# A change to a kernel

A Trainium2 kernel in raw Bass. Each change is traced through the code before it is run; then its result is given, and at the end why.

## The inputs

From the reference program:

~~~python
kernel_name = 'mk_prb_d1_jaxref_r8_a4a056'
~~~

The reference program's inputs, by name, type and shape:

~~~text
L0_attn_residual: float32 [32, 256, 128]
L0_attn_W_Q: float32 [16, 128, 64]
L0_attn_W_K: float32 [16, 128, 64]
L0_attn_W_V: float32 [16, 128, 64]
L0_attn_W_O: float32 [1024, 128]
L0_attn_b_Q: float32 [16, 64]
L0_attn_b_K: float32 [16, 64]
L0_attn_b_V: float32 [16, 64]
L0_attn_b_O: float32 [128]
L0_ffn_Wq: float32 [128, 128]
L0_ffn_routers: float32 [255, 128]
L0_ffn_leaf_keys: float32 [256, 128]
L0_ffn_leaf_values: float32 [256, 128]
L0_ffn_Wout_w: float32 [128, 128]
L0_ffn_Wout_b: float32 [128]
~~~

## The kernel

This version passes the check below. Parts that the changes do not touch are left out, as marked.

~~~python
import concourse.bass as bass
from concourse import mybir
from contextlib import ExitStack
def attention_and_tree_ffn(nc, x, wq_t, wk_t, wv, wo, bq_t, bk_t, bv, bo, ffn_wq, routers_t,
                           leaf_values_t, wout_t, wout_b, out):
    f32 = mybir.dt.float32
    f32r = mybir.dt.float32r
    ALU = mybir.AluOpType
    ACT = mybir.ActivationFunctionType
    BATCH, SEQ, DM = x.shape
    DH, HEADS, _ = wq_t.shape
    P = 128
    QT = SEQ // P
    PAIRS = HEADS // 2
    E = HEADS * DH
    NODES = routers_t.shape[1]
    LEAVES = NODES + 1
    DEPTH = LEAVES.bit_length() - 1
    LC = LEAVES // P
    SCALE = float(DH) ** -0.5
    EPS = 1e-5
    BLOCKS = 3 * P
    MASKED = -3.0e38
    VH = 512
    VQ = QT * E // VH
    PBUF = 4
    SLOTS = BATCH * PAIRS
    LOOP = 2 * PAIRS
    FIRST, START = -PAIRS, PAIRS
    TURNS = (SLOTS - START) // LOOP
    END = START + TURNS * LOOP
    T_LAG, V_LAG, O_LAG = 2, 4, 5
    SUM_SLOT = O_LAG - 1
    LAST = SLOTS + SUM_SLOT + 1
    TWOS = PAIRS // 2
    x_v = x.rearrange("b (t p) m -> b p t m", p=P)
    out_v = out.rearrange("b (t p) m -> b p t m", p=P)
    with ExitStack() as ctx:
        def sb(name, shape, dt=f32):
            return ctx.enter_context(nc.sbuf_tensor(name, shape, dt))
        def bank(name):
            return ctx.enter_context(nc.psum_tensor(name, [P, 512], f32))
        def sem(name):
            return ctx.enter_context(nc.semaphore(name))
        wqt = sb("wqt", [DH, HEADS, DM])
        wkt = sb("wkt", [DH, HEADS, DM])
        wv_f = sb("wv_f", [DM, E])
        wo_f = sb("wo_f", [P, PAIRS, DM])
        bqt = sb("bqt", [DH, HEADS])
        bkt = sb("bkt", [DH, HEADS])
        bv_b = sb("bv_b", [P, E])
        bo_b = sb("bo_b", [P, DM])
        wb_b = sb("wb_b", [P, DM])
        fwq = sb("fwq", [DM, DM])
        rt = sb("rt", [DM, LEAVES])
        lvt = sb("lvt", [DM, LEAVES])
        wot = sb("wot", [DM, DM])
        a_f = sb("a_f", [DM, HEADS, DM])
        a_hi = sb("a_hi", [DM, HEADS, DM], f32r)
        a_lo = sb("a_lo", [DM, HEADS, DM], f32r)
        wv_hi = sb("wv_hi", [DM, E], f32r)
        wv_lo = sb("wv_lo", [DM, E], f32r)
        rw_f = sb("rw_f", [DM, LEAVES])
        rw_hi = sb("rw_hi", [DM, LEAVES], f32r)
        rw_lo = sb("rw_lo", [DM, LEAVES], f32r)
        wo_hi = sb("wo_hi", [P, PAIRS, DM], f32r)
        wo_lo = sb("wo_lo", [P, PAIRS, DM], f32r)
        lw = sb("lw", [P, LC, DM])
        qbias = sb("qbias", [DM, HEADS])
        kbias_f = sb("kbias_f", [DM, HEADS])
        bqbk = sb("bqbk", [DH, HEADS])
        bqbk_sum = sb("bqbk_sum", [P, QT, HEADS])
        out_bias = sb("out_bias", [P, DM])
        ident = sb("ident", [P, P])
        ones = sb("ones", [P, P])
        mask = sb("mask", [P, BLOCKS])
# ... lines 77 to 82 left out
        eps = sb("eps", [P, QT])
# ... lines 84 to 86 left out
        xt_hi = [sb(f"xt_hi{i}", [DM, SEQ], f32r) for i in range(2)]
        xt_lo = [sb(f"xt_lo{i}", [DM, SEQ], f32r) for i in range(2)]
# ... lines 89 to 91 left out
        v_sb = [sb(f"v_sb{i}", [P, QT, E]) for i in range(2)]
# ... lines 93 to 110 left out
        ps_t = bank("ps_t")
        ps_o = bank("ps_o")
        ps_w = bank("ps_w")
        ps_x = bank("ps_x")
        loaded_qk = sem("loaded_qk")
        loaded_rest = sem("loaded_rest")
        const_set = sem("const_set")
        ident_made = sem("ident_made")
        mask_made = sem("mask_made")
        a_made = sem("a_made")
        a_kept = sem("a_kept")
        small_made = sem("small_made")
        rw_made = sem("rw_made")
        lw_made = sem("lw_made")
        lw_kept = sem("lw_kept")
        bqbk_made = sem("bqbk_made")
        setup_copied = sem("setup_copied")
        wo_made = sem("wo_made")
        setup_act = sem("setup_act")
        setup_dve = sem("setup_dve")
        waits_over = sem("waits_over")
        x_in = [sem("x_in0"), sem("x_in1")]
        stored = [sem("stored0"), sem("stored1")]
# ... lines 134 to 143 left out
        row_kept = sem("row_kept")
        row_scaled = sem("row_scaled")
        v_done = sem("v_done")
        v_kept = sem("v_kept")
        logits_done = sem("logits_done")
        tanh_made = sem("tanh_made")
# ... lines 150 to 176 left out
        def wait(eng, s, n, turn, per_turn):
            if n > 0:
                eng.wait_ge(s, count(n, turn, per_turn))
        def run(eng, slot):
            for g in range(FIRST, START):
                slot(g, None)
            with eng.Fori(0, TURNS) as turn:
                for g in range(START, START + LOOP):
                    slot(g, turn)
            for g in range(END, LAST + 1):
                slot(g, None)
        def is_pair(g):
            return 0 <= g < SLOTS
        def is_row(b):
            return 0 <= b < BATCH
        block = ctx.enter_context(nc.Block())
        @block.sync
        def _(sp):
            def load(dst, src, s):
                sp.dma_start(dst, src).then_inc(s, 16)
            def load_x(b, turn):
                wait(sp, res_made, b - 1, turn, 2)
                row = b if turn is None else turn * 2 + b
                sp.dma_start(xin[b % 2][:], x_v[bass.ds(row, 1)].rearrange("b p t m -> (b p) t m"))\
                    .then_inc(x_in[b % 2], 16)
            def store(b, turn):
                wait(sp, out_made, b + 1, turn, 2)
                row = b if turn is None else turn * 2 + b
                sp.dma_start(out_v[bass.ds(row, 1)].rearrange("b p t m -> (b p) t m"), res[b % 2][:])\
                    .then_inc(stored[b % 2], 16)
            load_x(0, None)
            load(wqt[:], wq_t, loaded_qk)
            load(wkt[:], wk_t, loaded_qk)
            load(bqt[:], bq_t, loaded_qk)
            load(bkt[:], bk_t, loaded_qk)
            load(wv_f[:].rearrange("m (h d) -> m h d", h=HEADS), wv.rearrange("h m d -> m h d"), loaded_rest)
            load(fwq[:], ffn_wq, loaded_rest)
            load(rt[:, 0:NODES], routers_t, loaded_rest)
            load(bv_b[:], bv.rearrange("h d -> (h d)")[None, :].to_broadcast([P, E]), loaded_rest)
            load_x(1, None)
            load(lvt[:], leaf_values_t, loaded_rest)
            load(wot[:], wout_t, loaded_rest)
            load(wo_f[:], wo.rearrange("(c p) m -> p c m", p=P), loaded_rest)
            load(bo_b[:], bo[None, :].to_broadcast([P, DM]), loaded_rest)
            load(wb_b[:], wout_b[None, :].to_broadcast([P, DM]), loaded_rest)
            load_x(2, None)
            turns = (BATCH - 4) // 2
            with sp.Fori(0, turns) as turn:
                for b in range(2):
                    load_x(b + 3, turn)
                    store(b, turn)
            for b in range(2 * turns, BATCH):
                if b + 3 < BATCH:
                    load_x(b + 3, None)
                store(b, None)
            for i in range(2):
                sp.wait_ge(stored[i], 16 * BATCH // 2)
        LOADS_QK, LOADS_REST = 4 * 16, 9 * 16
        a_banks = [ps_s[0], ps_s[1], ps_p[0], ps_p[1]]
        AH = 512 // DM
        @block.tensor
        def _(pe):
            def split_product(dst, lhs_hi, lhs_lo, rhs_hi, rhs_lo):
                nc.tensor.matmul(dst, lhs_hi, rhs_hi, start=True, stop=False)
                nc.tensor.matmul(dst, lhs_hi, rhs_lo, start=False, stop=False)
                return nc.tensor.matmul(dst, lhs_lo, rhs_hi, start=False, stop=True)
            pe.wait_ge(loaded_qk, LOADS_QK)
            for n, b in enumerate(a_banks):
                for h in range(AH * n, AH * n + AH):
                    last = nc.tensor.matmul(b[:, (h % AH) * DM:(h % AH + 1) * DM], wqt[:, h, :], wkt[:, h, :],
                                            start=True, stop=True)
                last.then_inc(a_made, 1)
            for h in range(HEADS):
                nc.tensor.matmul(ps_o[:, h:h + 1], wkt[:, h, :], bqt[:, h:h + 1], start=True, stop=True)
                nc.tensor.matmul(ps_o[:, HEADS + h:HEADS + h + 1], wqt[:, h, :], bkt[:, h:h + 1],
                                 start=True, stop=True)
            pe.wait_ge(const_set, 2)
            pe.wait_ge(bqbk_made, 1)
            nc.tensor.matmul(ps_o[:, 2 * HEADS:3 * HEADS], ones[0:DH, :], bqbk[:], start=True, stop=True)\
                .then_inc(small_made, 1)
            pe.wait_ge(loaded_rest, LOADS_REST)
            nc.tensor.matmul(ps_x[:, 0:LEAVES], fwq[:], rt[:], start=True, stop=True).then_inc(rw_made, 1)
            for c in range(LC):
                last = nc.tensor.matmul(ps_t[:, c * DM:(c + 1) * DM], lvt[:, c * P:(c + 1) * P], wot[:],
                                        start=True, stop=True)
            last.then_inc(lw_made, 1)
            pe.wait_ge(ident_made, 1)
            def transpose_probabilities(g, turn):
                wait(pe, p_scaled, g + 1, turn, LOOP)
                for h in range(2):
# ... lines 267 to 271 left out
            def scores(g, turn):
                wait(pe, t_split, g + 1, turn, LOOP)
                i, b = g % 2, g // PAIRS % 2
                if g == 0:
                    pe.wait_ge(a_kept, 4)
                for h in range(2):
                    wait(pe, exp_done[h], g, turn, LOOP)
                    nc.tensor.matmul(ps_s[h][:, 0:P], t_sb[i][:, h, 0:P], xt_f[b][:, 0:P], start=True, stop=True)
                    split_product(ps_s[h][:, P:BLOCKS], t_hi[i][:, h, :], t_lo[i][:, h, :],
                                  xt_hi[b][:], xt_lo[b][:]).then_inc(s_done[h], 1)
            def project(g, turn):
                b, n = g // PAIRS, g % PAIRS
                if n == 0:
                    wait(pe, xt_split, b + 1, turn, 2)
                if g == 0:
                    pe.wait_ge(lw_kept, 1)
                wait(pe, t_kept, g, turn, LOOP)
                for h in range(2):
                    last = split_product(ps_t[:, h * SEQ:(h + 1) * SEQ],
# ... lines 291 to 293 left out
            def attend(g, turn):
                b, n = g // PAIRS, g % PAIRS
                if n == 0:
                    wait(pe, v_kept, VQ * (b + 1), turn, 2 * VQ)
                if g == 0:
                    pe.wait_ge(setup_copied, 5)
                for h in range(2):
                    wait(pe, pt_kept[h], g + 2, turn, LOOP)
                wait(pe, at_split, g // 2, turn, LOOP // 2)
# ... lines 303 to 312 left out
            def project_out(g, turn):
                b, n, i = g // PAIRS, g % PAIRS, g // 2 % 2
                wait(pe, at_rounded, g // 2 + 1, turn, LOOP // 2)
                if g == 0:
                    pe.wait_ge(wo_made, 1)
                if n == 0:
                    wait(pe, out_made, b, turn, 2)
                for k, (w, at) in enumerate(((wo_hi, at_hi), (wo_lo, at_hi), (wo_hi, at_lo))):
# ... lines 321 to 327 left out
            def transpose_out(b, turn):
                wait(pe, sum_kept, b + 1, turn, 2)
                for t in range(QT):
                    last = nc.tensor.transpose(ps_w[:, t * DM:(t + 1) * DM], sum_t[:, t * P:(t + 1) * P], ident[:])
                last.then_inc(out_done, 1)
            def gate_logits(b, turn):
                wait(pe, v_kept, VQ * (b + 1), turn, 2 * VQ)
                for t in range(QT):
                    q = slice(t * P, (t + 1) * P)
                    last = split_product(ps_x[:, t * LEAVES:(t + 1) * LEAVES], xt_hi[b % 2][:, q],
                                         xt_lo[b % 2][:, q], rw_hi[:], rw_lo[:])
                last.then_inc(logits_done, 1)
            def transpose_leaves(b, turn):
                wait(pe, leaf_made, b + 1, turn, 2)
                wait(pe, tanh_made, min(b + 2, BATCH), turn, 2)
                for c in range(LC):
                    for t in range(QT):
# ... lines 345 to 347 left out
            def leaves_out(b, turn):
                wait(pe, leaft_kept, b + 1, turn, 2)
                for c in range(LC):
                    last = nc.tensor.matmul(ps_w[:, 0:SEQ], lw[:, c, :], leaf_t[:, c, :], start=False, stop=False,
                                            skip_group_check=True)
                last.then_inc(leaves_done, 1)
            def transpose_x(b, turn):
                wait(pe, xn_made, b + 1, turn, 2)
                wait(pe, leaft_kept, b - 1, turn, 2)
                if b == 0:
                    pe.wait_ge(setup_act, 1)
                for t in range(QT):
                    last = nc.tensor.transpose(ps_x[:, t * P:(t + 1) * P], xn[:, t, :], ident[:])
                last.then_inc(xt_done, 1)
            def row_bias(b, turn):
                wait(pe, xt_split, b + 1, turn, 2)
                if b == 0:
                    pe.wait_ge(setup_dve, 1)
                for t in range(QT):
                    last = nc.tensor.matmul(ps_x[:, t * HEADS:(t + 1) * HEADS], xt_f[b % 2][:, t * P:(t + 1) * P],
                                            kbias_f[:], start=True, stop=True)
                last.then_inc(row_done, 1)
            def values(b, j, turn):
                wait(pe, row_kept, b + 1, turn, 2)
                wait(pe, v_kept, VQ * b + j, turn, 2 * VQ)
                t, c = j // (E // VH), j % (E // VH)
                q = slice(t * P, (t + 1) * P)
                split_product(ps_x[:], xt_hi[b % 2][:, q], xt_lo[b % 2][:, q], wv_hi[:, c * VH:(c + 1) * VH],
                              wv_lo[:, c * VH:(c + 1) * VH]).then_inc(v_done, 1)
            def slot(g, turn):
                b, n = g // PAIRS, g % PAIRS
# ... lines 379 to 389 left out
                    transpose_x(b + 1, turn)
                if n == 3 and is_row(b + 1):
                    row_bias(b + 1, turn)
                if n >= 4 and is_row(b + 1):
                    values(b + 1, n - 4, turn)
                if (g - V_LAG) % 2 == 0 and is_pair(g - V_LAG):
                    attend(g - V_LAG, turn)
                if (g - O_LAG) % 2 == 0 and is_pair(g - O_LAG):
                    project_out(g - O_LAG, turn)
                if n == 2 and is_row(b - 1):
                    leaves_out(b - 1, turn)
                if n == SUM_SLOT and is_row(b - 1):
                    transpose_out(b - 1, turn)
            run(pe, slot)
        @block.vector
        def _(dve):
            V = nc.vector
            V.memset(rt[:, NODES:LEAVES], 0.0)
            V.memset(ones[:], 1.0).then_inc(const_set, 1)
            dve.wait_ge(loaded_qk, LOADS_QK)
            V.tensor_tensor(bqbk[:], bqt[:], bkt[:], ALU.mult).then_inc(bqbk_made, 1)
            for n, b in enumerate(a_banks):
                h = slice(AH * n, AH * n + AH)
                dve.wait_ge(a_made, n + 1)
                V.tensor_copy(a_f[:, h, :].rearrange("p h m -> p (h m)"), b[:]).then_inc(a_kept, 1)
                dve.wait_ge(a_kept, n + 1)
                V.tensor_copy(a_hi[:, h, :], a_f[:, h, :]).then_inc(setup_copied, 1)
                dve.wait_ge(setup_copied, n + 1)
                V.tensor_tensor(a_lo[:, h, :], a_f[:, h, :], a_hi[:, h, :].bitcast(f32), ALU.subtract)
            dve.wait_ge(small_made, 1)
            V.tensor_copy(qbias[:], ps_o[:, 0:HEADS])
            for t in range(QT):
                V.tensor_copy(bqbk_sum[:, t, :], ps_o[:, 2 * HEADS:3 * HEADS])
            V.tensor_copy(kbias_f[:], ps_o[:, HEADS:2 * HEADS]).then_inc(setup_copied, 1)
            dve.wait_ge(loaded_rest, LOADS_REST)
            V.tensor_tensor(out_bias[:], bo_b[:], wb_b[:], ALU.add)
            V.tensor_copy(wv_hi[:], wv_f[:]).then_inc(setup_copied, 1)
            dve.wait_ge(setup_copied, 6)
            V.tensor_tensor(wv_lo[:], wv_f[:], wv_hi[:].bitcast(f32), ALU.subtract)
            dve.wait_ge(setup_act, 1)
            V.tensor_copy(rw_hi[:], rw_f[:]).then_inc(setup_copied, 1)
            dve.wait_ge(setup_copied, 7)
            V.tensor_tensor(rw_lo[:], rw_f[:], rw_hi[:].bitcast(f32), ALU.subtract).then_inc(setup_dve, 1)
            V.tensor_copy(wo_hi[:], wo_f[:]).then_inc(setup_copied, 1)
            dve.wait_ge(setup_copied, 8)
            V.tensor_tensor(wo_lo[:], wo_f[:], wo_hi[:].bitcast(f32), ALU.subtract).then_inc(wo_made, 1)
            dve.wait_ge(mask_made, 1)
            def keep_transposed(g, turn):
                wait(dve, pt_done[0], g + 1, turn, LOOP)
                wait(dve, pv_done, g // 2 - 1, turn, LOOP // 2)
                V.tensor_copy(pt_sb[g % PBUF][:, 0, :], ps_p[0][:, 0:BLOCKS]).then_inc(pt_kept[0], 1)
# ... lines 441 to 500 left out
            def keep_xt(b, turn):
                i = b % 2
                wait(dve, xt_done, b + 1, turn, 2)
                wait(dve, s_done[1], PAIRS * (b - 1), turn, LOOP)
                V.tensor_copy(xt_f[i][:], ps_x[:, 0:SEQ]).then_inc(xt_kept, 1)
                wait(dve, xt_kept, 2 * b + 1, turn, 4)
                V.tensor_copy(xt_hi[i][:], xt_f[i][:]).then_inc(xt_kept, 1)
                wait(dve, xt_kept, 2 * b + 2, turn, 4)
                V.tensor_tensor(xt_lo[i][:], xt_f[i][:], xt_hi[i][:].bitcast(f32), ALU.subtract)\
                    .then_inc(xt_split, 1)
            def keep_row_bias(b, turn):
                i = b % 2
                wait(dve, row_done, b + 1, turn, 2)
                if b >= 2:
                    wait(dve, shift_made, 2 * PAIRS * (b - 1), turn, 2 * LOOP)
                V.tensor_tensor(row_b[:], ps_x[:, 0:QT * HEADS].rearrange("p (t h) -> p t h", t=QT),
                                bqbk_sum[:], ALU.add).then_inc(row_kept, 1)
                wait(dve, row_kept, b + 1, turn, 2)
                V.tensor_scalar(row_bs[:], row_b[:], SCALE, None, ALU.mult).then_inc(row_scaled, 1)
                wait(dve, row_scaled, 2 * b + 1, turn, 4)
                V.scalar_tensor_tensor(row_d[i][:], row_b[:], -SCALE, row_bs[:], ALU.mult, ALU.add)\
                    .then_inc(row_scaled, 1)
            def keep_values(b, j, turn):
                t, c = j // (E // VH), j % (E // VH)
                wait(dve, v_done, VQ * b + j + 1, turn, 2 * VQ)
                wait(dve, pv_done, TWOS * (b - 1), turn, 2 * TWOS)
                V.tensor_tensor(v_sb[b % 2][:, t, c * VH:(c + 1) * VH], ps_x[:], bv_b[:, c * VH:(c + 1) * VH],
                                ALU.add).then_inc(v_kept, 1)
            def split_attended(g, turn):
                i = g // 2 % 2
                wait(dve, at_rounded, g // 2 + 1, turn, LOOP // 2)
                wait(dve, wo_done, g // 2 - 1, turn, LOOP // 2)
                V.tensor_tensor(at_lo[i][:].rearrange("p j q -> p (j q)"), ps_o[:],
                                at_hi[i][:].bitcast(f32).rearrange("p j q -> p (j q)"), ALU.subtract)\
                    .then_inc(at_split, 1)
# ... lines 536 to 540 left out
            def slot(g, turn):
# ... lines 542 to 561 left out
                    keep_xt(b + 1, turn)
                if n == 3 and is_row(b + 1):
                    keep_row_bias(b + 1, turn)
                if n >= 4 and is_row(b + 1):
                    keep_values(b + 1, n - 4, turn)
            run(dve, slot)
        @block.scalar
        def _(act):
            A = nc.scalar
            act.wait_ge(rw_made, 1)
            A.activation(rw_f[:], ps_x[:, 0:LEAVES], ACT.Copy).then_inc(setup_act, 1)
            act.wait_ge(lw_made, 1)
            A.activation(lw[:].rearrange("p c m -> p (c m)"), ps_t[:, 0:LC * DM], ACT.Copy,
                         scale=float(0.5 ** DEPTH)).then_inc(lw_kept, 1)
            act.wait_ge(setup_copied, 5)
            def keep_transposed(g, h, turn):
                wait(act, pt_done[h], g + 1, turn, LOOP)
                wait(act, pv_done, g // 2 - 1, turn, LOOP // 2)
                A.activation(pt_sb[g % PBUF][:, h, :], ps_p[h][:, 0:BLOCKS], ACT.Copy).then_inc(pt_kept[h], 1)
            def exponentials(g, turn):
                i = g % 2
                wait(act, pt_done[1], g - PBUF + 1, turn, LOOP)
                wait(act, inv_made, g - 1, turn, LOOP)
                for h in range(2):
                    act.wait_ge(shift_made, count(2 * g + h + 1, turn, 2 * LOOP))
# ... lines 587 to 608 left out
            def gates(b, turn):
                wait(act, logits_done, b + 1, turn, 2)
                wait(act, branch_made, b, turn, 2)
                A.activation(th[:].rearrange("p t n -> p (t n)"), ps_x[:], ACT.Tanh, scale=0.5)\
                    .then_inc(tanh_made, 1)
            def keep_leaves(b, turn):
                wait(act, leaft_done, b + 1, turn, 2)
                wait(act, leaves_done, b, turn, 2)
                A.activation(leaf_t[:].rearrange("p c q -> p (c q)"), ps_x[:], ACT.Copy).then_inc(leaft_kept, 1)
# ... lines 618 to 630 left out
                    gates(b, turn)
                if n == 1 and is_row(b - 1):
                    keep_leaves(b - 1, turn)
            run(act, slot)
        @block.gpsimd
        def _(pool):
            G = nc.gpsimd
            G.memset(ident[:], 0.0)
            G.memset(minus_half[:], -0.5)
            G.memset(eps[:], EPS)
            G.memset(mask[:], 0.0).then_inc(const_set, 1)
            pool.wait_ge(const_set, 2)
            G.affine_select(out=ident[:], in_=ident[:], compare_op=ALU.not_equal, fill=1.0, base=0,
                            pattern=[[-1, P]], channel_multiplier=1).then_inc(ident_made, 1)
            G.affine_select(out=mask[:, 0:P], in_=mask[:, 0:P], compare_op=ALU.is_ge, fill=MASKED, base=0,
                            pattern=[[-1, P]], channel_multiplier=1)
            G.affine_select(out=mask[:, 2 * P:3 * P], in_=mask[:, 2 * P:3 * P], compare_op=ALU.is_ge,
                            fill=MASKED, base=0, pattern=[[-1, P]], channel_multiplier=1).then_inc(mask_made, 1)
            pool.wait_ge(setup_dve, 1)
            def scale_probabilities(g, turn):
                wait(pool, inv_made, g + 1, turn, LOOP)
                p, r = p_sb[g % PBUF], inv[g % 2]
                for t, (lo, hi) in enumerate(((0, P), (P, BLOCKS))):
                    last = G.tensor_tensor(p[:, :, lo:hi], p[:, :, lo:hi],
                                           r[:, :, t:t + 1].to_broadcast([P, 2, hi - lo]), ALU.mult)
                last.then_inc(p_scaled, 1)
            def reciprocal_deviation(b, turn):
                wait(pool, stats_made, b + 1, turn, 2)
                wait(pool, xn_made, b, turn, 2)
                G.tensor_tensor(var_eps[:], mv[:, :, 1], eps[:], ALU.add).then_inc(var_made, 1)
                wait(pool, var_made, b + 1, turn, 2)
                G.tensor_tensor(rstd[:], var_eps[:], minus_half[:], ALU.pow).then_inc(rstd_made, 1)
# ... lines 663 to 667 left out
            def tree_levels(b, levels, turn):
                for level in levels:
                    n = 2 ** level
                    if level == 1:
                        wait(pool, branch_made, b + 1, turn, 2)
                        parent = branch[:, :, 0, :]
                        wait(pool, leaft_done, b, turn, 2)
                    else:
                        parent = prob[level % 2][:, :, 0:n]
                        pool.wait_ge(level_made, count((DEPTH - 2) * b + level - 1, turn, 2 * (DEPTH - 2)))
                    last = G.tensor_tensor(
                        prob[(level + 1) % 2][:, :, 0:2 * n].rearrange("p t (n c) -> p t n c", c=2),
                        parent[:, :, :, None].to_broadcast([P, QT, n, 2]),
                        branch[:, :, n - 1:2 * n - 1, :], ALU.mult)
                    if level < DEPTH - 1:
                        last.then_inc(level_made, 1)
                    else:
                        last.then_inc(leaf_made, 1)
            def residual(b, turn):
                wait(pool, x_in[b % 2], 16 * (b // 2 + 1), turn, 16)
                wait(pool, xn_made, b + 1, turn, 2)
                wait(pool, stored[b % 2], 16 * (b // 2), turn, 16)
                G.tensor_tensor(res[b % 2][:], xin[b % 2][:],
                                out_bias[:, None, :].to_broadcast([P, QT, DM]), ALU.add).then_inc(res_made, 1)
            def slot(g, turn):
                b, n = g // PAIRS, g % PAIRS
# ... lines 694 to 700 left out
                    tree_levels(b, range(1, 5), turn)
                if n == 3 and is_row(b):
                    tree_levels(b, range(5, DEPTH), turn)
                if n == 7 and is_row(b + 1):
                    residual(b + 1, turn)
            run(pool, slot)
def kernel(**inputs):
    import numpy as np
    import concourse.bacc as bacc
    from concourse.bass_utils import run_bass_kernel_spmd
    def given(name):
        return np.asarray(inputs[name])
    laid_out = {
        "x": given("L0_attn_residual"),
        "wq_t": given("L0_attn_W_Q").transpose(2, 0, 1),
        "wk_t": given("L0_attn_W_K").transpose(2, 0, 1),
        "wv": given("L0_attn_W_V"),
        "wo": given("L0_attn_W_O"),
        "bq_t": given("L0_attn_b_Q").T,
        "bk_t": given("L0_attn_b_K").T,
        "bv": given("L0_attn_b_V"),
        "bo": given("L0_attn_b_O"),
        "ffn_wq": given("L0_ffn_Wq"),
# ... lines 724 to 730 left out
    for name, a in laid_out.items():
        a = np.ascontiguousarray(a)
        arrays[f"in_{name}"] = a
        args.append(nc.dram_tensor(f"in_{name}", a.shape, mybir.dt.from_np(a.dtype), kind="ExternalInput").ap())
    out = nc.dram_tensor("out", laid_out["x"].shape, mybir.dt.float32, kind="ExternalOutput").ap()
# ... lines 736 to 739 left out
~~~

## The check

Each version is built for the chip and then run in the instruction-level simulator with its race detector on. The run must end, and the outputs must be finite and agree with the reference within bounds. A version can fail by a data race, a semaphore race, a deadlock, NaN or inf, wrong values, a read of memory that it has not written, or a refusal by the build. The simulator fills memory that was never written with NaN and refuses most reads of bytes that still belong to an earlier tile. The race detector takes semaphore waits and drains, with what follows from them, as order. Queue order serves between TensorE's matmuls and transposes, except in the row-tile case below; on another engine it does not order a compute instruction's write after an earlier compute instruction's read, whatever the distance. It also counts as data races, when nothing orders them, two engines on one PSUM bank and 32-partition quadrant, reads included; two matmuls from different row tiles of one tiling mode into one bank and quadrant; and two Pool instructions in which different Q7 cores both read or both write the same 16 partitions, the cores being counted from each operand's start partition. A wait on an engine's compute instruction covers its earlier compute instructions. Most reads of SBUF or PSUM bytes last written under another tensor's name are refused, padding included.

## Change 1, to the kernel above

~~~diff
--- before.py
+++ after.py
@@ -8,7 +8,7 @@
     ALU = mybir.AluOpType
     ACT = mybir.ActivationFunctionType
     BATCH, SEQ, DM = x.shape
-    DH, HEADS, _ = wq_t.shape
+    HEADS, _, DH = wv.shape
     P = 128
     QT = SEQ // P
     PAIRS = HEADS // 2
@@ -26,7 +26,7 @@
     PBUF = 4
     SLOTS = BATCH * PAIRS
     LOOP = 2 * PAIRS
-    FIRST, START = -PAIRS, PAIRS
+    FIRST, START = -2, PAIRS
     TURNS = (SLOTS - START) // LOOP
     END = START + TURNS * LOOP
     T_LAG, V_LAG, O_LAG = 2, 4, 5
@@ -42,12 +42,12 @@
             return ctx.enter_context(nc.psum_tensor(name, [P, 512], f32))
         def sem(name):
             return ctx.enter_context(nc.semaphore(name))
-        wqt = sb("wqt", [DH, HEADS, DM])
-        wkt = sb("wkt", [DH, HEADS, DM])
+        wqt = sb("wqt", [P, PAIRS, DM])
+        wkt = sb("wkt", [P, PAIRS, DM])
         wv_f = sb("wv_f", [DM, E])
         wo_f = sb("wo_f", [P, PAIRS, DM])
-        bqt = sb("bqt", [DH, HEADS])
-        bkt = sb("bkt", [DH, HEADS])
+        bqt = sb("bqt", [P, PAIRS])
+        bkt = sb("bkt", [P, PAIRS])
         bv_b = sb("bv_b", [P, E])
         bo_b = sb("bo_b", [P, DM])
         wb_b = sb("wb_b", [P, DM])
@@ -55,12 +55,10 @@
         rt = sb("rt", [DM, LEAVES])
         lvt = sb("lvt", [DM, LEAVES])
         wot = sb("wot", [DM, DM])
-        a_f = sb("a_f", [DM, HEADS, DM])
         a_hi = sb("a_hi", [DM, HEADS, DM], f32r)
         a_lo = sb("a_lo", [DM, HEADS, DM], f32r)
         wv_hi = sb("wv_hi", [DM, E], f32r)
         wv_lo = sb("wv_lo", [DM, E], f32r)
-        rw_f = sb("rw_f", [DM, LEAVES])
         rw_hi = sb("rw_hi", [DM, LEAVES], f32r)
         rw_lo = sb("rw_lo", [DM, LEAVES], f32r)
         wo_hi = sb("wo_hi", [P, PAIRS, DM], f32r)
@@ -68,7 +66,7 @@
         lw = sb("lw", [P, LC, DM])
         qbias = sb("qbias", [DM, HEADS])
         kbias_f = sb("kbias_f", [DM, HEADS])
-        bqbk = sb("bqbk", [DH, HEADS])
+        by_head = sb("by_head", [P, 3, PAIRS, 2])
         bqbk_sum = sb("bqbk_sum", [P, QT, HEADS])
         out_bias = sb("out_bias", [P, DM])
         ident = sb("ident", [P, P])
@@ -112,22 +110,32 @@
         ps_o = bank("ps_o")
         ps_w = bank("ps_w")
         ps_x = bank("ps_x")
-        loaded_qk = sem("loaded_qk")
-        loaded_rest = sem("loaded_rest")
+        loaded_qk = [sem("loaded_qk0"), sem("loaded_qk1")]
+        loaded_biases = sem("loaded_biases")
+        loaded_ffn = sem("loaded_ffn")
+        loaded_v = sem("loaded_v")
+        loaded_leaves = sem("loaded_leaves")
+        loaded_out = sem("loaded_out")
         const_set = sem("const_set")
+        zeros_set = sem("zeros_set")
         ident_made = sem("ident_made")
         mask_made = sem("mask_made")
+        by_head_made = sem("by_head_made")
         a_made = sem("a_made")
-        a_kept = sem("a_kept")
-        small_made = sem("small_made")
+        a_rounded = sem("a_rounded")
+        a_split = sem("a_split")
+        biases_made = sem("biases_made")
+        biases_kept = sem("biases_kept")
         rw_made = sem("rw_made")
+        rw_rounded = sem("rw_rounded")
+        rw_split = sem("rw_split")
+        wv_rounded = sem("wv_rounded")
+        wv_split = sem("wv_split")
+        wo_rounded = sem("wo_rounded")
+        wo_split = sem("wo_split")
         lw_made = sem("lw_made")
         lw_kept = sem("lw_kept")
-        bqbk_made = sem("bqbk_made")
-        setup_copied = sem("setup_copied")
-        wo_made = sem("wo_made")
-        setup_act = sem("setup_act")
-        setup_dve = sem("setup_dve")
+        out_bias_made = sem("out_bias_made")
         waits_over = sem("waits_over")
         x_in = [sem("x_in0"), sem("x_in1")]
         stored = [sem("stored0"), sem("stored1")]
@@ -205,20 +213,22 @@
                 sp.dma_start(out_v[bass.ds(row, 1)].rearrange("b p t m -> (b p) t m"), res[b % 2][:])\
                     .then_inc(stored[b % 2], 16)
             load_x(0, None)
-            load(wqt[:], wq_t, loaded_qk)
-            load(wkt[:], wk_t, loaded_qk)
-            load(bqt[:], bq_t, loaded_qk)
-            load(bkt[:], bk_t, loaded_qk)
-            load(wv_f[:].rearrange("m (h d) -> m h d", h=HEADS), wv.rearrange("h m d -> m h d"), loaded_rest)
-            load(fwq[:], ffn_wq, loaded_rest)
-            load(rt[:, 0:NODES], routers_t, loaded_rest)
-            load(bv_b[:], bv.rearrange("h d -> (h d)")[None, :].to_broadcast([P, E]), loaded_rest)
+            load(bqt[:], bq_t, loaded_biases)
+            load(bkt[:], bk_t, loaded_biases)
+            for i in range(2):
+                half = slice(i * PAIRS // 2, (i + 1) * PAIRS // 2)
+                load(wqt[:, half, :], wq_t[:, half, :], loaded_qk[i])
+                load(wkt[:, half, :], wk_t[:, half, :], loaded_qk[i])
+            load(fwq[:], ffn_wq, loaded_ffn)
+            load(rt[:, 0:NODES], routers_t, loaded_ffn)
+            load(wv_f[:].rearrange("m (h d) -> m h d", h=HEADS), wv.rearrange("h m d -> m h d"), loaded_v)
+            load(bv_b[:], bv.rearrange("h d -> (h d)")[None, :].to_broadcast([P, E]), loaded_v)
             load_x(1, None)
-            load(lvt[:], leaf_values_t, loaded_rest)
-            load(wot[:], wout_t, loaded_rest)
-            load(wo_f[:], wo.rearrange("(c p) m -> p c m", p=P), loaded_rest)
-            load(bo_b[:], bo[None, :].to_broadcast([P, DM]), loaded_rest)
-            load(wb_b[:], wout_b[None, :].to_broadcast([P, DM]), loaded_rest)
+            load(lvt[:], leaf_values_t, loaded_leaves)
+            load(wot[:], wout_t, loaded_leaves)
+            load(wo_f[:], wo.rearrange("(c p) m -> p c m", p=P), loaded_out)
+            load(bo_b[:], bo[None, :].to_broadcast([P, DM]), loaded_out)
+            load(wb_b[:], wout_b[None, :].to_broadcast([P, DM]), loaded_out)
             load_x(2, None)
             turns = (BATCH - 4) // 2
             with sp.Fori(0, turns) as turn:
@@ -231,36 +241,42 @@
                 store(b, None)
             for i in range(2):
                 sp.wait_ge(stored[i], 16 * BATCH // 2)
-        LOADS_QK, LOADS_REST = 4 * 16, 9 * 16
         a_banks = [ps_s[0], ps_s[1], ps_p[0], ps_p[1]]
         AH = 512 // DM
+        def v_bank(b):
+            return ps_w if b == 0 else ps_x
         @block.tensor
         def _(pe):
             def split_product(dst, lhs_hi, lhs_lo, rhs_hi, rhs_lo):
                 nc.tensor.matmul(dst, lhs_hi, rhs_hi, start=True, stop=False)
                 nc.tensor.matmul(dst, lhs_hi, rhs_lo, start=False, stop=False)
                 return nc.tensor.matmul(dst, lhs_lo, rhs_hi, start=False, stop=True)
-            pe.wait_ge(loaded_qk, LOADS_QK)
-            for n, b in enumerate(a_banks):
+            def make_a(n):
+                pe.wait_ge(loaded_qk[n // 2], 2 * 16)
                 for h in range(AH * n, AH * n + AH):
-                    last = nc.tensor.matmul(b[:, (h % AH) * DM:(h % AH + 1) * DM], wqt[:, h, :], wkt[:, h, :],
+                    d = slice(h % 2 * DH, (h % 2 + 1) * DH)
+                    last = nc.tensor.matmul(a_banks[n][:, (h % AH) * DM:(h % AH + 1) * DM],
+                                            wqt[d, h // 2, :], wkt[d, h // 2, :], start=True, stop=True)
+                last.then_inc(a_made, 1)
+            def make_biases():
+                pe.wait_ge(by_head_made, 1)
+                for k, w in ((0, wkt), (1, wqt)):
+                    for n in range(PAIRS):
+                        nc.tensor.matmul(ps_o[:, k * HEADS + 2 * n:k * HEADS + 2 * n + 2], w[:, n, :],
+                                         by_head[:, k, n, :], start=True, stop=True)
+                nc.tensor.matmul(ps_o[:, 2 * HEADS:3 * HEADS], ones[:], by_head[:, 2, :, :]
+                                 .rearrange("p n h -> p (n h)"), start=True, stop=True).then_inc(biases_made, 1)
+            def make_rw():
+                pe.wait_ge(const_set, 1)
+                pe.wait_ge(loaded_ffn, 2 * 16)
+                nc.tensor.matmul(ps_w[:, 0:LEAVES], fwq[:], rt[:], start=True, stop=True).then_inc(rw_made, 1)
+            def make_lw():
+                pe.wait_ge(loaded_leaves, 2 * 16)
+                pe.wait_ge(tanh_made, 1)
+                for c in range(LC):
+                    last = nc.tensor.matmul(ps_x[:, c * DM:(c + 1) * DM], lvt[:, c * P:(c + 1) * P], wot[:],
                                             start=True, stop=True)
-                last.then_inc(a_made, 1)
-            for h in range(HEADS):
-                nc.tensor.matmul(ps_o[:, h:h + 1], wkt[:, h, :], bqt[:, h:h + 1], start=True, stop=True)
-                nc.tensor.matmul(ps_o[:, HEADS + h:HEADS + h + 1], wqt[:, h, :], bkt[:, h:h + 1],
-                                 start=True, stop=True)
-            pe.wait_ge(const_set, 2)
-            pe.wait_ge(bqbk_made, 1)
-            nc.tensor.matmul(ps_o[:, 2 * HEADS:3 * HEADS], ones[0:DH, :], bqbk[:], start=True, stop=True)\
-                .then_inc(small_made, 1)
-            pe.wait_ge(loaded_rest, LOADS_REST)
-            nc.tensor.matmul(ps_x[:, 0:LEAVES], fwq[:], rt[:], start=True, stop=True).then_inc(rw_made, 1)
-            for c in range(LC):
-                last = nc.tensor.matmul(ps_t[:, c * DM:(c + 1) * DM], lvt[:, c * P:(c + 1) * P], wot[:],
-                                        start=True, stop=True)
-            last.then_inc(lw_made, 1)
-            pe.wait_ge(ident_made, 1)
+                last.then_inc(lw_made, 1)
             def transpose_probabilities(g, turn):
                 wait(pe, p_scaled, g + 1, turn, LOOP)
                 for h in range(2):
@@ -272,8 +288,6 @@
             def scores(g, turn):
                 wait(pe, t_split, g + 1, turn, LOOP)
                 i, b = g % 2, g // PAIRS % 2
-                if g == 0:
-                    pe.wait_ge(a_kept, 4)
                 for h in range(2):
                     wait(pe, exp_done[h], g, turn, LOOP)
                     nc.tensor.matmul(ps_s[h][:, 0:P], t_sb[i][:, h, 0:P], xt_f[b][:, 0:P], start=True, stop=True)
@@ -283,8 +297,8 @@
                 b, n = g // PAIRS, g % PAIRS
                 if n == 0:
                     wait(pe, xt_split, b + 1, turn, 2)
-                if g == 0:
-                    pe.wait_ge(lw_kept, 1)
+                if b == 0 and n % 2 == 0:
+                    pe.wait_ge(a_split, n // 2 + 1)
                 wait(pe, t_kept, g, turn, LOOP)
                 for h in range(2):
                     last = split_product(ps_t[:, h * SEQ:(h + 1) * SEQ],
@@ -295,8 +309,6 @@
                 b, n = g // PAIRS, g % PAIRS
                 if n == 0:
                     wait(pe, v_kept, VQ * (b + 1), turn, 2 * VQ)
-                if g == 0:
-                    pe.wait_ge(setup_copied, 5)
                 for h in range(2):
                     wait(pe, pt_kept[h], g + 2, turn, LOOP)
                 wait(pe, at_split, g // 2, turn, LOOP // 2)
@@ -314,7 +326,7 @@
                 b, n, i = g // PAIRS, g % PAIRS, g // 2 % 2
                 wait(pe, at_rounded, g // 2 + 1, turn, LOOP // 2)
                 if g == 0:
-                    pe.wait_ge(wo_made, 1)
+                    pe.wait_ge(wo_split, 1)
                 if n == 0:
                     wait(pe, out_made, b, turn, 2)
                 for k, (w, at) in enumerate(((wo_hi, at_hi), (wo_lo, at_hi), (wo_hi, at_lo))):
@@ -331,7 +343,11 @@
                     last = nc.tensor.transpose(ps_w[:, t * DM:(t + 1) * DM], sum_t[:, t * P:(t + 1) * P], ident[:])
                 last.then_inc(out_done, 1)
             def gate_logits(b, turn):
-                wait(pe, v_kept, VQ * (b + 1), turn, 2 * VQ)
+                if b == 0:
+                    pe.wait_ge(rw_split, 1)
+                    pe.wait_ge(row_kept, 1)
+                else:
+                    wait(pe, v_kept, VQ * (b + 1), turn, 2 * VQ)
                 for t in range(QT):
                     q = slice(t * P, (t + 1) * P)
                     last = split_product(ps_x[:, t * LEAVES:(t + 1) * LEAVES], xt_hi[b % 2][:, q],
@@ -354,15 +370,15 @@
             def transpose_x(b, turn):
                 wait(pe, xn_made, b + 1, turn, 2)
                 wait(pe, leaft_kept, b - 1, turn, 2)
-                if b == 0:
-                    pe.wait_ge(setup_act, 1)
+                if b == 1:
+                    pe.wait_ge(lw_kept, 1)
                 for t in range(QT):
                     last = nc.tensor.transpose(ps_x[:, t * P:(t + 1) * P], xn[:, t, :], ident[:])
                 last.then_inc(xt_done, 1)
             def row_bias(b, turn):
                 wait(pe, xt_split, b + 1, turn, 2)
                 if b == 0:
-                    pe.wait_ge(setup_dve, 1)
+                    pe.wait_ge(biases_kept, 1)
                 for t in range(QT):
                     last = nc.tensor.matmul(ps_x[:, t * HEADS:(t + 1) * HEADS], xt_f[b % 2][:, t * P:(t + 1) * P],
                                             kbias_f[:], start=True, stop=True)
@@ -372,7 +388,9 @@
                 wait(pe, v_kept, VQ * b + j, turn, 2 * VQ)
                 t, c = j // (E // VH), j % (E // VH)
                 q = slice(t * P, (t + 1) * P)
-                split_product(ps_x[:], xt_hi[b % 2][:, q], xt_lo[b % 2][:, q], wv_hi[:, c * VH:(c + 1) * VH],
+                if b == 0 and j == 0:
+                    pe.wait_ge(wv_split, 1)
+                split_product(v_bank(b)[:], xt_hi[b % 2][:, q], xt_lo[b % 2][:, q], wv_hi[:, c * VH:(c + 1) * VH],
                               wv_lo[:, c * VH:(c + 1) * VH]).then_inc(v_done, 1)
             def slot(g, turn):
                 b, n = g // PAIRS, g % PAIRS
@@ -390,8 +408,12 @@
                     transpose_x(b + 1, turn)
                 if n == 3 and is_row(b + 1):
                     row_bias(b + 1, turn)
-                if n >= 4 and is_row(b + 1):
-                    values(b + 1, n - 4, turn)
+                if n >= VQ and 0 < b + 1 < BATCH:
+                    values(b + 1, n - VQ, turn)
+                if g == 1:
+                    make_lw()
+                if 0 <= g < VQ:
+                    values(0, g, None)
                 if (g - V_LAG) % 2 == 0 and is_pair(g - V_LAG):
                     attend(g - V_LAG, turn)
                 if (g - O_LAG) % 2 == 0 and is_pair(g - O_LAG):
@@ -400,40 +422,48 @@
                     leaves_out(b - 1, turn)
                 if n == SUM_SLOT and is_row(b - 1):
                     transpose_out(b - 1, turn)
+            make_a(0)
+            pe.wait_ge(ident_made, 1)
+            transpose_x(0, None)
+            make_a(1)
+            make_a(2)
+            make_a(3)
+            make_biases()
+            make_rw()
+            row_bias(0, None)
             run(pe, slot)
         @block.vector
         def _(dve):
             V = nc.vector
-            V.memset(rt[:, NODES:LEAVES], 0.0)
-            V.memset(ones[:], 1.0).then_inc(const_set, 1)
-            dve.wait_ge(loaded_qk, LOADS_QK)
-            V.tensor_tensor(bqbk[:], bqt[:], bkt[:], ALU.mult).then_inc(bqbk_made, 1)
-            for n, b in enumerate(a_banks):
+            def lay_biases_by_head():
+                dve.wait_ge(zeros_set, 1)
+                dve.wait_ge(loaded_biases, 2 * 16)
+                for h in range(2):
+                    d = slice(h * DH, (h + 1) * DH)
+                    V.tensor_copy(by_head[d, 0, :, h], bqt[d, :])
+                    V.tensor_copy(by_head[d, 1, :, h], bkt[d, :])
+                    last = V.tensor_tensor(by_head[d, 2, :, h], bqt[d, :], bkt[d, :], ALU.mult)
+                last.then_inc(by_head_made, 1)
+            def split_a(n):
                 h = slice(AH * n, AH * n + AH)
-                dve.wait_ge(a_made, n + 1)
-                V.tensor_copy(a_f[:, h, :].rearrange("p h m -> p (h m)"), b[:]).then_inc(a_kept, 1)
-                dve.wait_ge(a_kept, n + 1)
-                V.tensor_copy(a_hi[:, h, :], a_f[:, h, :]).then_inc(setup_copied, 1)
-                dve.wait_ge(setup_copied, n + 1)
-                V.tensor_tensor(a_lo[:, h, :], a_f[:, h, :], a_hi[:, h, :].bitcast(f32), ALU.subtract)
-            dve.wait_ge(small_made, 1)
-            V.tensor_copy(qbias[:], ps_o[:, 0:HEADS])
-            for t in range(QT):
-                V.tensor_copy(bqbk_sum[:, t, :], ps_o[:, 2 * HEADS:3 * HEADS])
-            V.tensor_copy(kbias_f[:], ps_o[:, HEADS:2 * HEADS]).then_inc(setup_copied, 1)
-            dve.wait_ge(loaded_rest, LOADS_REST)
-            V.tensor_tensor(out_bias[:], bo_b[:], wb_b[:], ALU.add)
-            V.tensor_copy(wv_hi[:], wv_f[:]).then_inc(setup_copied, 1)
-            dve.wait_ge(setup_copied, 6)
-            V.tensor_tensor(wv_lo[:], wv_f[:], wv_hi[:].bitcast(f32), ALU.subtract)
-            dve.wait_ge(setup_act, 1)
-            V.tensor_copy(rw_hi[:], rw_f[:]).then_inc(setup_copied, 1)
-            dve.wait_ge(setup_copied, 7)
-            V.tensor_tensor(rw_lo[:], rw_f[:], rw_hi[:].bitcast(f32), ALU.subtract).then_inc(setup_dve, 1)
-            V.tensor_copy(wo_hi[:], wo_f[:]).then_inc(setup_copied, 1)
-            dve.wait_ge(setup_copied, 8)
-            V.tensor_tensor(wo_lo[:], wo_f[:], wo_hi[:].bitcast(f32), ALU.subtract).then_inc(wo_made, 1)
-            dve.wait_ge(mask_made, 1)
+                dve.wait_ge(a_rounded, n + 1)
+                V.tensor_tensor(a_lo[:, h, :].rearrange("p h m -> p (h m)"), a_banks[n][:],
+                                a_hi[:, h, :].bitcast(f32).rearrange("p h m -> p (h m)"), ALU.subtract)\
+                    .then_inc(a_split, 1)
+            def keep_biases():
+                dve.wait_ge(biases_made, 1)
+                V.tensor_copy(qbias[:], ps_o[:, 0:HEADS])
+                V.tensor_copy(kbias_f[:], ps_o[:, HEADS:2 * HEADS])
+                for t in range(QT):
+                    last = V.tensor_copy(bqbk_sum[:, t, :], ps_o[:, 2 * HEADS:3 * HEADS])
+                last.then_inc(biases_kept, 1)
+            def split_weights(hi, lo, exact, rounded, split):
+                dve.wait_ge(rounded, 1)
+                V.tensor_tensor(lo, exact, hi.bitcast(f32), ALU.subtract).then_inc(split, 1)
+            def split_out_weights():
+                split_weights(wo_hi[:], wo_lo[:], wo_f[:], wo_rounded, wo_split)
+                dve.wait_ge(loaded_out, 3 * 16)
+                V.tensor_tensor(out_bias[:], bo_b[:], wb_b[:], ALU.add).then_inc(out_bias_made, 1)
             def keep_transposed(g, turn):
                 wait(dve, pt_done[0], g + 1, turn, LOOP)
                 wait(dve, pv_done, g // 2 - 1, turn, LOOP // 2)
@@ -524,7 +554,7 @@
                 t, c = j // (E // VH), j % (E // VH)
                 wait(dve, v_done, VQ * b + j + 1, turn, 2 * VQ)
                 wait(dve, pv_done, TWOS * (b - 1), turn, 2 * TWOS)
-                V.tensor_tensor(v_sb[b % 2][:, t, c * VH:(c + 1) * VH], ps_x[:], bv_b[:, c * VH:(c + 1) * VH],
+                V.tensor_tensor(v_sb[b % 2][:, t, c * VH:(c + 1) * VH], v_bank(b)[:], bv_b[:, c * VH:(c + 1) * VH],
                                 ALU.add).then_inc(v_kept, 1)
             def split_attended(g, turn):
                 i = g // 2 % 2
@@ -562,18 +592,41 @@
                     keep_xt(b + 1, turn)
                 if n == 3 and is_row(b + 1):
                     keep_row_bias(b + 1, turn)
-                if n >= 4 and is_row(b + 1):
-                    keep_values(b + 1, n - 4, turn)
+                if n >= VQ and 0 < b + 1 < BATCH:
+                    keep_values(b + 1, n - VQ, turn)
+                if g == 1:
+                    split_out_weights()
+                if 0 <= g < VQ:
+                    keep_values(0, g, None)
+            V.memset(rt[:, NODES:LEAVES], 0.0)
+            V.memset(ones[:], 1.0).then_inc(const_set, 1)
+            row_stats(0, None)
+            lay_biases_by_head()
+            normalize(0, None)
+            keep_xt(0, None)
+            for n in range(len(a_banks)):
+                split_a(n)
+            keep_biases()
+            keep_row_bias(0, None)
+            split_weights(rw_hi[:], rw_lo[:], ps_w[:, 0:LEAVES], rw_rounded, rw_split)
+            split_weights(wv_hi[:], wv_lo[:], wv_f[:], wv_rounded, wv_split)
+            dve.wait_ge(mask_made, 1)
             run(dve, slot)
         @block.scalar
         def _(act):
             A = nc.scalar
-            act.wait_ge(rw_made, 1)
-            A.activation(rw_f[:], ps_x[:, 0:LEAVES], ACT.Copy).then_inc(setup_act, 1)
-            act.wait_ge(lw_made, 1)
-            A.activation(lw[:].rearrange("p c m -> p (c m)"), ps_t[:, 0:LC * DM], ACT.Copy,
-                         scale=float(0.5 ** DEPTH)).then_inc(lw_kept, 1)
-            act.wait_ge(setup_copied, 5)
+            def round_a(n):
+                h = slice(AH * n, AH * n + AH)
+                act.wait_ge(a_made, n + 1)
+                A.activation(a_hi[:, h, :].rearrange("p h m -> p (h m)"), a_banks[n][:], ACT.Copy)\
+                    .then_inc(a_rounded, 1)
+            def keep_lw():
+                act.wait_ge(lw_made, 1)
+                A.activation(lw[:].rearrange("p c m -> p (c m)"), ps_x[:, 0:LC * DM], ACT.Copy,
+                             scale=float(0.5 ** DEPTH)).then_inc(lw_kept, 1)
+            def round_out_weights():
+                act.wait_ge(loaded_out, 3 * 16)
+                A.activation(wo_hi[:], wo_f[:], ACT.Copy).then_inc(wo_rounded, 1)
             def keep_transposed(g, h, turn):
                 wait(act, pt_done[h], g + 1, turn, LOOP)
                 wait(act, pv_done, g // 2 - 1, turn, LOOP // 2)
@@ -631,22 +684,36 @@
                     gates(b, turn)
                 if n == 1 and is_row(b - 1):
                     keep_leaves(b - 1, turn)
+                if g == 0:
+                    round_out_weights()
+                if g == 1:
+                    keep_lw()
+            for n in range(len(a_banks)):
+                round_a(n)
+            act.wait_ge(rw_made, 1)
+            A.activation(rw_hi[:], ps_w[:, 0:LEAVES], ACT.Copy).then_inc(rw_rounded, 1)
+            act.wait_ge(loaded_v, 2 * 16)
+            A.activation(wv_hi[:], wv_f[:], ACT.Copy).then_inc(wv_rounded, 1)
+            act.wait_ge(biases_kept, 1)
             run(act, slot)
         @block.gpsimd
         def _(pool):
             G = nc.gpsimd
             G.memset(ident[:], 0.0)
             G.memset(minus_half[:], -0.5)
-            G.memset(eps[:], EPS)
-            G.memset(mask[:], 0.0).then_inc(const_set, 1)
+            G.memset(eps[:], EPS).then_inc(const_set, 1)
+            G.memset(by_head[:], 0.0).then_inc(zeros_set, 1)
             pool.wait_ge(const_set, 2)
             G.affine_select(out=ident[:], in_=ident[:], compare_op=ALU.not_equal, fill=1.0, base=0,
                             pattern=[[-1, P]], channel_multiplier=1).then_inc(ident_made, 1)
-            G.affine_select(out=mask[:, 0:P], in_=mask[:, 0:P], compare_op=ALU.is_ge, fill=MASKED, base=0,
-                            pattern=[[-1, P]], channel_multiplier=1)
-            G.affine_select(out=mask[:, 2 * P:3 * P], in_=mask[:, 2 * P:3 * P], compare_op=ALU.is_ge,
-                            fill=MASKED, base=0, pattern=[[-1, P]], channel_multiplier=1).then_inc(mask_made, 1)
-            pool.wait_ge(setup_dve, 1)
+            def make_mask():
+                G.memset(mask[:], 0.0).then_inc(zeros_set, 1)
+                pool.wait_ge(zeros_set, 2)
+                G.affine_select(out=mask[:, 0:P], in_=mask[:, 0:P], compare_op=ALU.is_ge, fill=MASKED, base=0,
+                                pattern=[[-1, P]], channel_multiplier=1)
+                G.affine_select(out=mask[:, 2 * P:3 * P], in_=mask[:, 2 * P:3 * P], compare_op=ALU.is_ge,
+                                fill=MASKED, base=0, pattern=[[-1, P]], channel_multiplier=1)\
+                    .then_inc(mask_made, 1)
             def scale_probabilities(g, turn):
                 wait(pool, inv_made, g + 1, turn, LOOP)
                 p, r = p_sb[g % PBUF], inv[g % 2]
@@ -686,6 +753,8 @@
             def residual(b, turn):
                 wait(pool, x_in[b % 2], 16 * (b // 2 + 1), turn, 16)
                 wait(pool, xn_made, b + 1, turn, 2)
+                if b == 0:
+                    pool.wait_ge(out_bias_made, 1)
                 wait(pool, stored[b % 2], 16 * (b // 2), turn, 16)
                 G.tensor_tensor(res[b % 2][:], xin[b % 2][:],
                                 out_bias[:, None, :].to_broadcast([P, QT, DM]), ALU.add).then_inc(res_made, 1)
@@ -701,8 +770,12 @@
                     tree_levels(b, range(1, 5), turn)
                 if n == 3 and is_row(b):
                     tree_levels(b, range(5, DEPTH), turn)
-                if n == 7 and is_row(b + 1):
+                if g == 4:
+                    residual(0, None)
+                if n == 7 and 0 < b + 1 < BATCH:
                     residual(b + 1, turn)
+            reciprocal_deviation(0, None)
+            make_mask()
             run(pool, slot)
 def kernel(**inputs):
     import numpy as np
@@ -710,14 +783,20 @@
     from concourse.bass_utils import run_bass_kernel_spmd
     def given(name):
         return np.asarray(inputs[name])
+    def by_pairs(w):
+        heads, model, dims = w.shape
+        return w.transpose(0, 2, 1).reshape(heads // 2, 2 * dims, model).transpose(1, 0, 2)
+    def bias_by_pairs(b):
+        heads, dims = b.shape
+        return b.reshape(heads // 2, 2 * dims).T
     laid_out = {
         "x": given("L0_attn_residual"),
-        "wq_t": given("L0_attn_W_Q").transpose(2, 0, 1),
-        "wk_t": given("L0_attn_W_K").transpose(2, 0, 1),
+        "wq_t": by_pairs(given("L0_attn_W_Q")),
+        "wk_t": by_pairs(given("L0_attn_W_K")),
         "wv": given("L0_attn_W_V"),
         "wo": given("L0_attn_W_O"),
-        "bq_t": given("L0_attn_b_Q").T,
-        "bk_t": given("L0_attn_b_K").T,
+        "bq_t": bias_by_pairs(given("L0_attn_b_Q")),
+        "bk_t": bias_by_pairs(given("L0_attn_b_K")),
         "bv": given("L0_attn_b_V"),
         "bo": given("L0_attn_b_O"),
         "ffn_wq": given("L0_ffn_Wq"),
~~~

### Trace

1. Diff in order.
- Shapes: `HEADS, _, DH = wv.shape`; `FIRST` goes from -8 to -2.
- Tensors: `wqt`/`wkt` become `[P, PAIRS, DM]` and `bqt`/`bkt` become `[P, PAIRS]`. `a_f`, `rw_f`, `bqbk` go; `by_head` comes.
- Semaphores: the loads are split into `loaded_qk[0..1]`, `loaded_biases`, `loaded_ffn`, `loaded_v`, `loaded_leaves`, `loaded_out`. `zeros_set`, the `*_rounded`/`*_split` pairs, `biases_*` and `out_bias_made` are added.
- SP: load order and the halves of the QK loads.
- PE: `make_a`, `make_biases` (ps_o), `make_rw` (ps_w), `make_lw` (ps_x, slot 1). Waits change in scores, project, attend, project_out, gate_logits, transpose_x, row_bias. `values(0, j)` goes to ps_w in slots 0..3. A prologue is added.
- DVE: `lay_biases_by_head`, `split_a`, `keep_biases`, `split_weights`, `split_out_weights`, and a prologue.
- ACT: `round_a`, `keep_lw`, `round_out_weights`.
- Pool: `by_head` memset, `make_mask`, `residual(0)` at slot 4.
- Host: weights laid out by pairs.

2. Sizes. `wo_f` takes `(c p)` with p=128 into `[P, PAIRS, DM]`, so E = 128*PAIRS and DH = 64. Transposing `xn[:, t, :]` into ps_x and the four `a_banks` fit DM = 128, AH = 4, HEADS = 16, PAIRS = 8, E = 1024. QT = 2 follows from `BLOCKS`, and VQ = 2*1024/512 = 4, the old constant 4. The dependence on DH = 64 is all that the next steps need.

3. Host layout. `by_pairs` gives partition `(h%2)*64 + d`, column group `h//2`. `make_a` reads `wqt[d, h // 2, :]` with `d = slice(h % 2 * DH, ...)`. The values agree: head 3 is partitions 64..127, pair 1. The loaded halves also agree: heads 0..7 are pairs 0..3, and `loaded_qk[n // 2]` at 32 covers both loads.

4. `make_a(0)` by hand. The old operands started at partition 0 for every head. Now:
- h=0: K = partitions 0..63, output `ps_s[0][:, 0:128]`, all 128 partitions.
- h=1: K = partitions 64..127, output `ps_s[0][:, 128:256]`.
- h=2: 0..63, output columns 256..383.
- h=3: 64..127, output columns 384..511.

Each has M = 128. The Trainium skill's TensorE page says that the row tile follows from where the operands start in SBUF, so heads 0 and 1 are row tiles 0 and 64 of one tiling mode (64 rows by 128 columns).

5. Does anything order h=0 against h=1? Only `last.then_inc(a_made, 1)` after the fourth matmul carries a semaphore, and no wait stands between the four. Queue order between TensorE instructions is excluded across row tiles by the check. The Trainium skill's PSUM page states that different row tiles cannot access the same bank at the same time, that software must synchronise them, and that two such writes to one bank and quadrant raise the collision error. Disjoint columns do not help, because the unit is bank and quadrant; all four quadrants are shared. The suspicion stands: a conflict at the second matmul of `make_a(0)`, repeated in all four banks.

6. Could something else strike earlier? Prologue deadlock: PE waits `loaded_qk[0]`, issues `make_a(0)`, then waits `ident_made`. Pool gives it after `const_set` 2, from its own `eps` memset and DVE's `ones` memset, both issued without a prior wait. `transpose_x(0)` needs `xn_made`. Parts of `row_stats` and `normalize` are left out; `reciprocal_deviation(0)` follows the ident step on Pool and needs only `stats_made`. DVE's `lay_biases_by_head` needs `zeros_set` 1 (Pool, before any of its waits) and the bias loads. No cycle shows.

7. Rest of the prologue. `round_a(n)` needs `a_made`; `split_a(n)` needs `a_rounded`, so ACT's and DVE's reads of one bank are serial. `make_biases` needs `by_head_made`; `keep_biases` needs `biases_made`; `row_bias(0)` needs `biases_kept` and `xt_split`. `make_rw` uses ps_w, read by ACT under `rw_made` and then by DVE under `rw_rounded`. All feed forward.

8. Semaphore race on `const_set`? `pe.wait_ge(const_set, 1)` has two incrementing engines. But PE has already passed `ident_made`, which Pool gave after `wait_ge(const_set, 2)`, so both increments precede the wait. It closes. `zeros_set` has Pool alone, and DVE's 1 comes from the `by_head` memset, the first.

9. Written before read? `by_head` is zeroed whole, then DVE fills `by_head[d, k, :, h]` for both halves; the wait on `zeros_set` orders the memset first. `ones` precedes `by_head_made` on DVE. `rt` column 127 is set by the memset before the `ones` increment, and the other columns by `loaded_ffn` at 32. DVE operands in `lay_biases_by_head` start at 0 or 64 together, so no mixed quadrants.

10. ps_x and ps_w in the first slots. `gate_logits(0)` waits `row_kept` 1, so DVE's read of ps_x is over. `make_lw` at slot 1 waits `tanh_made` 1, after ACT's read of all ps_x. `transpose_x(1)` waits `lw_kept`. `values(0, 0)` waits `wv_split`, which DVE gives after both reads of the rw product in ps_w; values 1..3 wait `v_kept` j. `attend(0)` at slot 4 waits `v_kept` 4, so ps_w is free before `project_out(0)` at slot 5.

11. ps_s and ps_p reuse. PE passed `biases_kept`, which DVE gives after all four `split_a`, and those followed ACT's `a_rounded`; later writes to these banks are ordered. `residual(0)` waits `out_bias_made`, given by DVE in slot 1, with its loads placed ahead of `load_x(2)`, so SP does not block them.

12. Forecast. The remaining synchronisation holds in the printed lines, and the numbers would come out right by arithmetic. The alternating 64-row operands in `make_a` put unsynchronised matmuls of two row tiles into one bank and quadrant, at PE's second matmul and on every schedule. The race detector should report a data race on PSUM there first.

Verdict before the run: it fails with a data race (chance of passing: 6 in 100).

### Result

The version failed with a data race.

~~~text
PsumBankConflict: PSUM bank conflict (core 0): PE WRITE(ps_s0) and the earlier PE WRITE(ps_s0) both use PSUM bank 0, partitions 0-31, and nothing orders them: the earlier instruction is PE instruction #1 and engine PE is only synchronized with PE instructions through #0. PSUM collision: two Tensor Engine matmuls from different row tiles (stationary operands at SBUF partitions 0 and 64, tiling mode 64x128) write the same PSUM bank quadrant (partitions 0-127 and 0-127) without ordering. The PE array runs different row tiles of one tiling mode concurrently; on trn2 this is NRT error 1004 (PSUM_COLLISION) at 4 or more fp32 columns per matmul and silently wrong sums at 1-2 columns.
Prior Instruction I-127 :  PE Matmult wait:S[loaded_qk0]>=32 out=[dt.float32@ps_s0_set:[[512, 128], [1, 128]]] in=[dt.float32@wkt_set:[[1024, 64], [1, 128]], dt.float32@wqt_set:[[1024, 64], [1, 128]]] start_tensor_calc=True stop_tensor_calc=True tile_size=(64, 128) tile_position=(0, 0) 
Current Instruction I-128 :  PE Matmult out=[dt.float32@ps_s0_set+128:[[512, 128], [1, 128]]] in=[dt.float32@wkt_set+65536:[[1024, 64], [1, 128]], dt.float32@wqt_set+65536:[[1024, 64], [1, 128]]] start_tensor_calc=True stop_tensor_calc=True tile_size=(64, 128) tile_position=(64, 0) 
~~~

## Trying a fix

Steps 4 and 5 found this: PE instruction #1 is head 1, with operands at partition 64, writing `ps_s0` after head 0 at partition 0, in tiling mode 64x128, with PE synchronized only through #0. With heads of both row tiles in each bank, each bank needs a completion wait or an explicit drain between its row tiles; with the heads assigned to the banks as here, grouping them by parity needs the fewest.

~~~diff
--- before.py
+++ after.py
@@ -254,9 +254,12 @@
             def make_a(n):
                 pe.wait_ge(loaded_qk[n // 2], 2 * 16)
-                for h in range(AH * n, AH * n + AH):
-                    d = slice(h % 2 * DH, (h % 2 + 1) * DH)
-                    last = nc.tensor.matmul(a_banks[n][:, (h % AH) * DM:(h % AH + 1) * DM],
-                                            wqt[d, h // 2, :], wkt[d, h // 2, :], start=True, stop=True)
-                last.then_inc(a_made, 1)
+                for r in range(2):
+                    d = slice(r * DH, (r + 1) * DH)
+                    if n + r > 0:
+                        pe.wait_ge(a_made, 2 * n + r)
+                    for h in range(AH * n + r, AH * n + AH, 2):
+                        last = nc.tensor.matmul(a_banks[n][:, (h % AH) * DM:(h % AH + 1) * DM],
+                                                wqt[d, h // 2, :], wkt[d, h // 2, :], start=True, stop=True)
+                    last.then_inc(a_made, 1)
             def make_biases():
                 pe.wait_ge(by_head_made, 1)
@@ -618,5 +621,5 @@
             def round_a(n):
                 h = slice(AH * n, AH * n + AH)
-                act.wait_ge(a_made, n + 1)
+                act.wait_ge(a_made, 2 * (n + 1))
                 A.activation(a_hi[:, h, :].rearrange("p h m -> p (h m)"), a_banks[n][:], ACT.Copy)\
                     .then_inc(a_rounded, 1)
~~~

In every bank the odd heads start only after the even heads have completed, and each later group waits for the one before, so no row-tile pair stays unordered. `a_made` now ends at 8; ACT, its only other reader, waits for 2, 4, 6 and 8. PE's waits count its own earlier increments, so they cannot deadlock. The remaining risk is a second fault in the left-out slot code, hidden behind this early stop. Chance of passing: 82 in 100.

The patched version passed the check.

The pass confirms the order inside each bank. The patch cures the fault but over-orders: the `r == 0` waits separate matmuls in different banks, which the rule does not ask for. "PE instruction #1 is head 1" is false: #1 is the earlier matmul, head 0. Had each bank held one row tile alone, no wait between row tiles would be needed. The patched version was not run on a chip.

## Why change 1 failed

The deciding rule stands in the message, the check and the Trainium skill's PSUM page: different row tiles of one tiling mode may not write one bank and quadrant at once, and queue order does not serve there. In the earlier kernel, `wqt` and `wkt` were `[DH, HEADS, DM]`, so every head started at partition 0, in one row tile. The hazard is real on a chip: the page reports error 1004 at 4 or more fp32 columns, and these write 128.

The trace in hindsight. The forecast was right, and steps 4 and 5 decided it. The message's stride of 1024, its 64 rows and its 128 columns confirm PAIRS = 8, DM = 128 and DH = 64 of step 2.

Step 9 is false in "`rt` column 127 is set by the memset". `ps_s[h][:, P:BLOCKS]` takes `xt_hi[b][:]`, so SEQ = 256; `keep_leaves` copies 512 columns as (c q), so LC = 2 and LEAVES = 256. `NODES:LEAVES` is column 255. The conclusion stands, as that column is still set.

Step 6 rests partly on the left-out `row_stats` and `normalize`, step 10 on left-out slot lines. The patched version's pass shows no further fault in what it keeps.

To carry over. When a change starts matmul operands at different partitions, so that they fall in different row tiles of one tiling mode, check that these do not write one PSUM bank and quadrant without a semaphore wait or another completion order between them; disjoint columns of one bank and queue order are not enough.
